# A change to a kernel

A Trainium2 kernel in raw Bass. Each change is traced through the code before it is run; then its result is given, and at the end why.

## The inputs

From the reference program:

~~~python
kernel_name = 'mk_flamingo_gated_d1_seqx_r8_ab9dc0'
~~~

The reference program's inputs, by name, type and shape:

~~~text
x: float32 [64, 64, 128]
ctx_1024: float32 [64, 64, 128]
g_xattn: float32 [1]
g_ffn: float32 [1]
L0_xattn_Wq: float32 [128, 128]
L0_xattn_bq: float32 [128]
L0_xattn_Wk: float32 [128, 128]
L0_xattn_bk: float32 [128]
L0_xattn_Wv: float32 [128, 128]
L0_xattn_bv: float32 [128]
L0_xattn_Wo: float32 [128, 128]
L0_xattn_bo: float32 [128]
L0_ffn_sg: float32 [352, 128]
L0_ffn_su: float32 [352, 128]
L0_ffn_sd: float32 [128, 352]
L0_ffn_rg: float32 [7, 352, 128]
L0_ffn_ru: float32 [7, 352, 128]
L0_ffn_rd: float32 [7, 128, 352]
L0_ffn_wr: float32 [7, 128]
L0_ffn_rb: float32 [7]
~~~

## The kernel

This version passes the check below. Parts that the changes do not touch are left out, as marked.

~~~python
from contextlib import ExitStack
import concourse.bass as bass
from concourse import mybir
F32 = mybir.dt.float32
F32R = mybir.dt.float32r
BF16 = mybir.dt.bfloat16
ALU = mybir.AluOpType
ACT = mybir.ActivationFunctionType
AX = mybir.AxisListType
P = 128
D = 128
B, L = 64, 64
H, DK = 16, 8
U = L // 2
I = 352
E = 8
GB = 8
NG = B // GB
GT = GB * L
NT = GT // P
CH = [(0, 128), (128, 128), (256, 96)]
NC_ = len(CH)
NS = E * NC_
HS = 5
VW = DK + 1
SCORES_AT = {6 + 3 * (b // 2) + b % 2: b for b in range(GB)}
TRANSPOSE_AT = {n + 1: b for n, b in SCORES_AT.items()}
CONTEXT_AT = {9 + 3 * m: m for m in range(NT)}
NORMALISE_AT = {n + 1: m for n, m in CONTEXT_AT.items()}
PROJECT_AT = {n + 2: m for n, m in CONTEXT_AT.items()}
QEXP_AT = {n - 3: b for n, b in SCORES_AT.items()}
BIG = 1e30
EPS = 1e-5
SCALE = float(DK) ** -0.5
def gated_block(nc, x, ctxT, gates, wq, bq, wk, bk, wv, bv, wo, bo, wgu, wd, wrT, rb, out):
    st = ExitStack()
    with st:
        def sb(name, shape, dt=F32):
            return st.enter_context(nc.sbuf_tensor(name, shape, dt))
        def sem(name):
            return st.enter_context(nc.semaphore(name))
        bank = [st.enter_context(nc.psum_tensor(f"bank{i}", [P, 512], F32)) for i in range(8)]
        ident = sb("ident", [P, P])
        quadpick = sb("quadpick", [P, GB, 4, L], BF16)
        picked = sb("picked", [P, GB, 4])
        quadmask = sb("quadmask", [P, 4])
        headsum = sb("headsum", [P, GB, P])
        rowmask = sb("rowmask", [P, 4])
        halfmask = sb("halfmask", [P, 2])
        pick16 = sb("pick16", [16, E, P], F32R)
# ... lines 51 to 53 left out
        bqk = sb("bqk", [P, 2])
# ... lines 55 to 63 left out
        GUW = E * 2 * I
        gu_hi = sb("gu_hi", [P, GUW], F32R)
        gu_lo = sb("gu_lo", [P, GUW], F32R)
        wd_hi = sb("wd_hi", [P, NC_, E * D], F32R)
        wd_lo = sb("wd_lo", [P, NC_, E * D], F32R)
# ... lines 69 to 83 left out
        qsq = xnT
# ... lines 85 to 89 left out
        bias = sb("bias", [P, L])
        seld = sb("seld", [P, 2, L])
        selP = sb("selP", [P, NT, H])
        vblk = sb("vblk", [P, GB * 8, 2, VW])
        mx = sb("mx", [P, 2, 8])
        prob = sb("prob", [P, 2, 8, L])
        pick16f = prob[0:16].rearrange("p s a k -> p (s a k)").rearrange("p (e n) -> p e n", e=E)
        probT = sb("probT", [P, 2, 512])
        vtmp = probT[:, 0].rearrange("p (b d) -> p b d", b=4)
# ... lines 99 to 105 left out
        lg = sb("lg", [P, NT, 7])
        lt = sb("lt", [P, NT, 7])
        oh1 = sb("oh1", [P, NT, 7])
        oh2 = sb("oh2", [P, NT, 7])
        rs = sb("rs", [P, 8, NT])
        W = sb("W", [P, NT, 8])
        W16 = sb("W16", [P, NT, 16])
        whi = sb("whi", [P, NT, 8], F32R)
        WT = sb("WT", [16, GT], F32R)
        work = sb("work", [P, 7168])
        wB = work[:, 0:1024].rearrange("p (s t) -> p s t", s=2)
        acc = work[:, 1024:1536]
        yw = work[:, 1536:2048]
        fin = work[:, 2048:2560].rearrange("p (m d) -> p m d", m=NT)
        x2keep = work[:, 2560:3072].rearrange("p (m d) -> p m d", m=NT)
        tg = work[:, 4096:5120].rearrange("p (s t) -> p s t", s=2)
        ag = work[:, 5120:6144].rearrange("p (s t) -> p s t", s=2)
        hg = work[:, 6144:7168].rearrange("p (s t) -> p s t", s=2)
        h_hi = sb("h_hi", [P, HS, GT], F32R)
        h_lo = sb("h_lo", [P, HS, GT], F32R)
        small_in = sem("small_in")
        wqkv_in = sem("wqkv_in")
        wgt_a_in = sem("wgt_a_in")
        wgt_b_in = sem("wgt_b_in")
        wgt_c_in = sem("wgt_c_in")
        wgt_c2_in = sem("wgt_c2_in")
        c_ident = sem("c_ident")
        c_gp = sem("c_gp")
        c_masks = sem("c_masks")
        c_zero = sem("c_zero")
        c_pick = sem("c_pick")
        rowmask_ok = sem("rowmask_ok")
        pick_ok = sem("pick_ok")
        tgate_ok = sem("tgate_ok")
        tbo_ok = sem("tbo_ok")
        wr_ok = sem("wr_ok")
        wgt_hi = sem("wgt_hi")
        wgt_lo = sem("wgt_lo")
        wgt_c_hi = sem("wgt_c_hi")
        wgt_c_lo = sem("wgt_c_lo")
        x_in = sem("x_in")
        ctx_in = sem("ctx_in")
        out_done = sem("out_done")
# ... lines 149 to 160 left out
        qsq_ok = sem("qsq_ok")
# ... lines 162 to 170 left out
        vtmp_ok = sem("vtmp_ok")
        vblk_ok = sem("vblk_ok")
# ... lines 173 to 195 left out
        lg_ok = sem("lg_ok")
        rt_ok = sem("rt_ok")
        dif_ok = sem("dif_ok")
        edif_ok = sem("edif_ok")
        w_ok = sem("w_ok")
# ... lines 201 to 211 left out
        lo_ok = sem("lo_ok")
# ... lines 213 to 218 left out
        arrived = sem("arrived")
# ... lines 220 to 223 left out
        def meet(eng):
            eng.drain().then_inc(arrived, 1)
            eng.wait_ge(go[eng.engine], 1)
            eng.sem_inc(go[eng.engine], -1)
        def meet_pool(gp):
            gp.drain()
            gp.wait_ge(arrived, 4)
            gp.sem_inc(arrived, -4)
            gp.sem_clear(counted)
            for sem_ in go.values():
                gp.sem_inc(sem_, 1)
        x_v = x.rearrange("(t p) d -> p t d", p=P)
        out_v = out.rearrange("(t p) d -> p t d", p=P)
        @block.sync
        def _(sp):
# ... lines 239 to 261 left out
            for dst, src in ((bqk[:, 0:1], bq.unsqueeze(1)), (bqk[:, 1:2], bk.unsqueeze(1)),
# ... lines 263 to 265 left out
                             (rb_b[:], rb.unsqueeze(0).broadcast_to([P, 7])),
                             (gate_in[:], gates.unsqueeze(0).broadcast_to([P, 2]))):
                sp.dma_start(dst, src).then_inc(small_in, 16)
            half = GUW // 2
            sp.dma_start(work[:, 0:half], wgu[:, 0:half]).then_inc(wgt_a_in, 16)
            sp.dma_start(work[:, half:GUW], wgu[:, half:GUW]).then_inc(wgt_b_in, 16)
            sp.dma_start(work[0:96, GUW:GUW + E * D].rearrange("p (e h) -> p e h", e=E),
                         wd[:, 256:352, :].rearrange("e i h -> i e h")).then_inc(wgt_c2_in, 16)
            next_group(1)
            sp.wait_ge(wgt_hi, 1)
            sp.wait_ge(wgt_lo, 1)
            for c in range(2):
                sp.dma_start(work[:, c * E * D:(c + 1) * E * D].rearrange("p (e h) -> p e h", e=E),
                             wd[:, c * P:(c + 1) * P, :].rearrange("e i h -> i e h")).then_inc(wgt_c_in, 16)
            sp.wait_ge(x_in, 32)
            sp.wait_ge(ctx_in, 64)
            meet(sp)
# ... lines 283 to 299 left out
        def _(gp):
# ... lines 301 to 317 left out
            gp.affine_select(out=pick16f, in_=pick16f, compare_op=ALU.not_equal, fill=1.0, base=-E,
                             pattern=[[-1, E], [0, P]], channel_multiplier=1).then_inc(c_pick, 1)
            def expand_queries(b):
                gp.tensor_tensor(
                    qexp[:, b], q[:, b * L:(b + 1) * L].unsqueeze(1).broadcast_to([P, 4, L]),
                    rowmask[:].unsqueeze(2).broadcast_to([P, 4, L]), ALU.mult).then_inc(qexp_ok, 1)
            def spread_values(hv):
                gp.wait_ge(vtmp_ok, hv + 1)
                for px in range(2):
                    src = vtmp.rearrange("p b (j x c d) -> p (b j) x c d", j=4, x=2, c=2)[:, :, px]
                    dst = vblk[:, hv * 32:hv * 32 + 32, px, 0:DK].rearrange("p (n c) d -> p n c d", c=2)
                    gp.tensor_scalar(dst, src, halfmask[:, px:px + 1], None, ALU.mult).then_inc(vblk_ok, 1)
            def attend(n):
                if n == 0:
                    gp.wait_ge(var_ok, 1)
                    gp.tensor_tensor(rstd[:], ve[:], negh[:], ALU.pow).then_inc(rstd_ok, 1)
                if n == 1:
                    gp.wait_ge(tbo_ok, 1)
                    gp.tensor_tensor(xpb[:], xg[:], tbo[:].unsqueeze(1).broadcast_to([P, NT, D]),
                                     ALU.add).then_inc(xpb_ok, 1)
                if n == 2:
                    gp.wait_ge(q_ok, 1)
                    gp.tensor_tensor(qsq[:], q[:], q[:], ALU.mult).then_inc(qsq_ok, 1)
                    gp.wait_ge(rowmask_ok, 1)
                    gp.wait_ge(c_zero, 8)
                if n in QEXP_AT:
                    expand_queries(QEXP_AT[n])
                if n == 5:
                    spread_values(0)
                if n == 7:
                    spread_values(1)
                if n == 21:
                    gp.wait_ge(var2_ok, 1)
                    gp.tensor_tensor(rstd2[:], ve2[:], negh[:], ALU.pow).then_inc(rstd2_ok, 1)
            def weights_lo():
                half = GUW // 2
                for k in range(2):
                    gp.wait_ge(wgt_hi, k + 1)
                    gp.tensor_tensor(gu_lo[:, k * half:(k + 1) * half], work[:, k * half:(k + 1) * half],
                                     gu_hi[:, k * half:(k + 1) * half].bitcast(F32),
                                     ALU.subtract).then_inc(wgt_lo, 1)
                gp.wait_ge(wgt_c_hi, 1)
                gp.tensor_tensor(wd_lo[0:96, 2], work[0:96, GUW:GUW + E * D], wd_hi[0:96, 2].bitcast(F32),
                                 ALU.subtract).then_inc(wgt_c_lo, 1)
                for c in range(2):
                    gp.wait_ge(wgt_c_hi, c + 2)
                    gp.tensor_tensor(wd_lo[:, c], work[:, c * E * D:(c + 1) * E * D],
                                     wd_hi[:, c].bitcast(F32), ALU.subtract).then_inc(wgt_c_lo, 1)
            def lo_part(n):
                w = CH[n % 3][1]
                gp.wait_ge(hi_ok, n + 1)
                gp.tensor_tensor(h_lo[0:w, n % HS], hg[0:w, n % 2], h_hi[0:w, n % HS].bitcast(F32),
                                 ALU.subtract).then_inc(lo_ok, 1)
            def add_expert(e):
                gp.wait_ge(yw_ok, e + 1)
                if e == 0:
                    gp.tensor_copy(acc, yw).then_inc(acc_ok, 1)
                else:
                    gp.wait_ge(acc_ok, e)
                    gp.tensor_tensor(acc, acc, yw, ALU.add).then_inc(acc_ok, 1)
            def iteration(experts, attention):
                for n in range(NS):
                    if attention and n == 0:
                        attend(0)
                    if experts and n >= 1:
                        lo_part(n - 1)
                    if experts and n % 3 == 2 and n >= 5:
                        add_expert((n - 5) // 3)
                    if attention and n > 0:
                        attend(n)
                if experts:
                    lo_part(NS - 1)
                    add_expert(E - 1)
            iteration(False, True)
            weights_lo()
            meet_pool(gp)
            iteration(True, True)
            meet_pool(gp)
# ... lines 396 to 400 left out
        def _(act):
            act.wait_ge(small_in, 16 * 7)
            act.activation(tgate[:], gate_in[:], ACT.Tanh).then_inc(tgate_ok, 1)
            def weights_hi():
                half = GUW // 2
                for k, arrived in enumerate((wgt_a_in, wgt_b_in)):
                    act.wait_ge(arrived, 16)
                    act.copy(gu_hi[:, k * half:(k + 1) * half],
                             work[:, k * half:(k + 1) * half]).then_inc(wgt_hi, 1)
                act.wait_ge(wgt_c2_in, 16)
                act.copy(wd_hi[0:96, 2], work[0:96, GUW:GUW + E * D]).then_inc(wgt_c_hi, 1)
                act.wait_ge(wgt_c_in, 32)
                for c in range(2):
                    act.copy(wd_hi[:, c], work[:, c * E * D:(c + 1) * E * D]).then_inc(wgt_c_hi, 1)
            def probT_copy(b):
                act.wait_ge(pT_ps, b + 1)
                if b == 0:
                    act.wait_ge(vblk_ok, 4)
                if b >= 2:
                    act.wait_ge(pv_ps, b - 1)
                act.copy(probT[:, b % 2], bank[6][:]).then_inc(pT_ok, 1)
# ... lines 422 to 426 left out
            def round_h(n):
                w = CH[n % 3][1]
                act.wait_ge(h_ok, n + 1)
                if n >= HS:
                    act.wait_ge(y_ps, (n - HS) // 3 + 1)
                act.copy(h_hi[0:w, n % HS], hg[0:w, n % 2]).then_inc(hi_ok, 1)
# ... lines 433 to 438 left out
            def weight_copy(e):
                act.wait_ge(wB_ps, e + 1)
                act.copy(wB[:, e % 2], bank[4][:]).then_inc(wB_ok, 1)
            def attend(n):
                if n == 1:
                    act.wait_ge(xnT_ps, 1)
                    act.copy(xnT[:], bank[5][:]).then_inc(xnT_ok, 1)
                if n == 2:
                    act.wait_ge(q_ps, 1)
                    act.activation(q[:], bank[6][:], ACT.Identity, bias=bqk[:, 0:1]).then_inc(q_ok, 1)
                    act.wait_ge(c_zero, 1)
                    for j in range(4):
                        r = slice(32 * j, 32 * j + 32)
                        act.activation(kquad[r, j], bank[7][r, :], ACT.Identity,
                                       bias=bqk[r, 1:2]).then_inc(k_ok, 1)
            def exponentials(b):
                act.wait_ge(sub_ok, b + 1)
                act.activation(prob[:, b % 2], prob[:, b % 2], ACT.Exp, scale=SCALE).then_inc(exp_ok, 1)
            def iteration(experts, attention):
                for n in range(NS):
# ... lines 459 to 466 left out
                    if experts:
                        if n >= 1:
                            round_h(n - 1)
                        if n == 2:
                            act.wait_ge(wT_ps, 1)
                            act.copy(WT[:], bank[4][0:16, :]).then_inc(wT_ok, 1)
                        if n == 1:
                            act.wait_ge(dif_ok, 1)
                            act.activation(rs[:, 3], rs[:, 2], ACT.Exp).then_inc(edif_ok, 1)
                        if n % 3 == 0 and n >= 3:
                            weight_copy(n // 3 - 1)
                    if attention:
                        attend(n)
                if experts:
                    weight_copy(E - 1)
                    round_h(NS - 1)
                if attention:
                    act.wait_ge(xn2T_ps, 1)
                    if experts:
                        act.wait_ge(u_ps, NS)
                    act.copy(xhi[:], bank[6][:]).then_inc(xhi_ok, 1)
            iteration(False, True)
            weights_hi()
            meet(act)
            iteration(True, True)
            meet(act)
# ... lines 493 to 497 left out
        def _(dve):
# ... lines 499 to 502 left out
            dve.wait_ge(c_zero, 4)
            dve.memset(halfmask[0:64, 0:1], 1.0).then_inc(c_zero, 1)
            dve.memset(halfmask[64:128, 1:2], 1.0).then_inc(c_zero, 1)
            dve.memset(vblk[0:64, :, 0, DK:VW], 1.0).then_inc(c_zero, 1)
            dve.memset(vblk[64:128, :, 1, DK:VW], 1.0).then_inc(c_zero, 1)
            dve.wait_ge(c_ident, 1)
            dve.tensor_reduce(picked[:], ident[:].rearrange("p (b j r) -> p b r j", b=GB, j=4), AX.X,
                              ALU.add).then_inc(c_zero, 1)
            dve.tensor_reduce(quadmask[:], ident[:].rearrange("p (b j r) -> p j b r", b=GB, j=4), AX.XY,
                              ALU.add).then_inc(c_zero, 1)
            dve.wait_ge(c_zero, 10)
            dve.tensor_copy(quadpick[:], picked[:].unsqueeze(3).broadcast_to([P, GB, 4, L])).then_inc(c_zero, 1)
            dve.wait_ge(c_masks, 1)
            dve.tensor_reduce(rowmask[:], headsum[:, 0, 0:H].rearrange("p (j r) -> p r j", r=4), AX.X,
                              ALU.add).then_inc(rowmask_ok, 1)
            dve.wait_ge(c_pick, 1)
            dve.tensor_copy(pick16[:], pick16f).then_inc(pick_ok, 1)
            def first_norm():
                for m in range(NT):
                    i = dve.bn_stats(stats[:, m], xg[:, m])
                i.then_inc(bn_ok, 1)
                dve.wait_ge(bn_ok, 1)
                for m in range(NT):
                    i = dve.bn_aggr(mv[:, m], stats[:, m])
                i.then_inc(mv_ok, 1)
                dve.wait_ge(mv_ok, 1)
                dve.tensor_scalar(ve[:], mv[:, :, 1], EPS, None, ALU.add).then_inc(var_ok, 1)
                dve.wait_ge(rstd_ok, 1)
                for m in range(NT):
                    i = dve.tensor_scalar(xn[:, m], xg[:, m], mv[:, m, 0:1], rstd[:, m:m + 1],
                                          ALU.subtract, ALU.mult)
                i.then_inc(xn_ok, 1)
# ... lines 535 to 605 left out
            def second_norm():
                dve.wait_ge(rstd2_ok, 1)
                for m in range(NT):
                    i = dve.tensor_scalar(xn2[:, m], x2[:, m], mv2[:, m, 0:1], rstd2[:, m:m + 1],
                                          ALU.subtract, ALU.mult)
                i.then_inc(xn2_ok, 1)
            def take_logits():
                dve.tensor_tensor(lg[:], bank[7][:, 0:NT * 8].rearrange("p (m e) -> p m e", e=8)[:, :, 0:7],
                                  rb_b[:].unsqueeze(1).broadcast_to([P, NT, 7]), ALU.add).then_inc(lg_ok, 1)
            def top2():
                k = [0]
                def step(ins):
                    k[0] += 1
                    ins.then_inc(rt_ok, 1)
                    dve.wait_ge(rt_ok, k[0])
                b7 = lambda a: a.unsqueeze(2).broadcast_to([P, NT, 7])
                first = firstof[:].unsqueeze(1).broadcast_to([P, NT, 7])
                m1, m2, dif, edif, den, w1, w2, v = (rs[:, i] for i in range(8))
                dve.wait_ge(lg_ok, 1)
                for top, pick in ((m1, oh1), (m2, oh2)):
                    step(dve.tensor_reduce(top, lg[:], AX.X, ALU.max))
                    step(dve.tensor_tensor(lt[:], lg[:], b7(top), ALU.is_equal))
                    step(dve.tensor_tensor(lt[:], lt[:], first, ALU.mult))
                    step(dve.tensor_reduce(v, lt[:], AX.X, ALU.max))
                    step(dve.tensor_tensor(pick[:], lt[:], b7(v), ALU.is_equal))
                    if pick is oh1:
                        dve.scalar_tensor_tensor(lg[:], oh1[:], -BIG, lg[:], ALU.mult, ALU.add).then_inc(w_ok, 1)
                        dve.wait_ge(w_ok, 1)
                dve.tensor_tensor(dif, m2, m1, ALU.subtract).then_inc(dif_ok, 1)
                dve.wait_ge(edif_ok, 1)
                dve.tensor_scalar(den, edif, 1.0, 2.0, ALU.add, ALU.mult).then_inc(w_ok, 1)
                dve.wait_ge(w_ok, 2)
                dve.reciprocal(w1, den).then_inc(w_ok, 1)
                dve.wait_ge(w_ok, 3)
                dve.tensor_tensor(w2, edif, w1, ALU.mult).then_inc(w_ok, 1)
                dve.tensor_tensor(oh1[:], oh1[:], b7(w1), ALU.mult).then_inc(w_ok, 1)
                dve.wait_ge(w_ok, 5)
                dve.tensor_tensor(oh2[:], oh2[:], b7(w2), ALU.mult).then_inc(w_ok, 1)
                dve.wait_ge(w_ok, 6)
                dve.tensor_tensor(W[:, :, 1:8], oh1[:], oh2[:], ALU.add).then_inc(w_ok, 1)
                dve.wait_ge(w_ok, 7)
                dve.tensor_copy(whi[:], W[:]).then_inc(w_ok, 1)
                dve.wait_ge(w_ok, 8)
                dve.tensor_copy(W16[:, :, 0:8], whi[:].bitcast(F32))
                dve.tensor_tensor(W16[:, :, 8:16], W[:], whi[:].bitcast(F32), ALU.subtract).then_inc(var_w, 1)
            def weigh(e):
                dve.wait_ge(y_ps, e + 1)
                dve.wait_ge(wB_ok, e + 1)
                if e >= 1:
                    dve.wait_ge(acc_ok, e)
                dve.tensor_tensor(yw, bank[4][:], wB[:, e % 2], ALU.mult).then_inc(yw_ok, 1)
# ... lines 657 to 674 left out
            def attend(n):
                if n == 3:
                    choose()
                if n == 4:
                    value_bias(0)
                if n == 5:
                    query_mask()
                if n == 6:
                    value_bias(1)
                if n in SCORES_AT:
                    softmax_shift(SCORES_AT[n])
                if n in PROJECT_AT:
                    residual(PROJECT_AT[n])
                if n == 20:
                    second_var()
                if n == 21:
                    second_norm()
            def iteration(experts, attention, finishing):
                if experts:
                    take_logits()
                for n in range(NS):
                    if attention and n == 0:
                        first_norm()
                    if attention and n in NORMALISE_AT:
                        normalise(NORMALISE_AT[n])
                    if experts:
                        hidden(n)
                        if n == 0:
                            if finishing:
                                finish(1)
                                dve.wait_ge(fin_ok, 1)
                            dve.tensor_copy(x2keep, x2[:]).then_inc(keep_ok, 1)
                            top2()
                        if n % 3 == 2 and n >= 5:
                            weigh((n - 5) // 3)
                    if attention:
                        attend(n)
                if attention:
                    dve.wait_ge(xhi_ok, 1)
                    dve.tensor_tensor(xlo[:], bank[6][:], xhi[:].bitcast(F32), ALU.subtract).then_inc(xlo_ok, 1)
                if experts:
                    weigh(E - 1)
            once()
            dve.wait_ge(x_in, 16)
            iteration(False, True, False)
# ... lines 720 to 728 left out
        def _(pe):
            def values(hv):
                if hv:
                    pe.wait_ge(vtmp_ok, 1)
                else:
                    pe.wait_ge(k_ok, 4)
                for b in range(4):
                    i = pe.matmul(bank[7][:, b * D:(b + 1) * D],
                                  ctx[:, hv * 4 + b].rearrange("p a l -> p (a l)"), wv_sb[:],
                                  start=True, stop=True)
                i.then_inc(v_ps, 1)
# ... lines 740 to 753 left out
            def prob_transposes(b):
                pe.wait_ge(exp_ok, b + 1)
                if b == 0:
                    pe.wait_ge(selP_ok, 2)
                else:
                    pe.wait_ge(pT_ok, b)
                for j in range(4):
                    i = pe.transpose(bank[6][:, j * P:(j + 1) * P],
                                     prob[:, b % 2, 2 * j:2 * j + 2].rearrange("p a k -> p (a k)"), ident[:])
                i.then_inc(pT_ps, 1)
            def context(b):
                pe.wait_ge(pT_ok, b + 1)
                pe.wait_ge(vblk_ok, 2 * (b // 4) + 2)
                if b == 0:
                    pe.wait_ge(vtmp_ok, 2)
                elif b % 2 == 0:
                    pe.wait_ge(x2_ok, b // 2)
                r = slice(64 * (b % 2), 64 * (b % 2) + 64)
                for n in range(8):
                    i = pe.matmul(bank[7][r, n * 2 * VW:(n + 1) * 2 * VW], probT[:, b % 2, n * 64:(n + 1) * 64],
                                  vblk[:, b * 8 + n].rearrange("p x v -> p (x v)"), start=True, stop=True)
                i.then_inc(pv_ps, 1)
# ... lines 776 to 781 left out
            def second_transposes():
                pe.wait_ge(xn2_ok, 1)
                pe.wait_ge(pT_ok, GB)
                for m in range(NT):
                    i = pe.transpose(bank[6][:, m * P:(m + 1) * P], xn2[:, m], ident[:])
                i.then_inc(xn2T_ps, 1)
# ... lines 788 to 799 left out
            def spread_weight(e):
                if e == 0:
                    pe.wait_ge(wT_ok, 1)
                else:
                    pe.wait_ge(yw_ok, e)
                pe.matmul(bank[4][:], pick16[:, e], WT[:], start=True, stop=True).then_inc(wB_ps, 1)
# ... lines 806 to 812 left out
                    for k, (wt, xx) in enumerate(((gu_hi, xhi), (gu_hi, xlo), (gu_lo, xhi))):
                        i = pe.matmul(bank[bk_][0:w, :], wt[:, o:o + w], xx[:], start=k == 0, stop=k == 2)
                    i.then_inc(sem_, 1)
            def down(e):
                pe.wait_ge(lo_ok, 3 * e + 3)
                pe.wait_ge(wB_ok, e + 1)
                for c in range(3):
                    w = CH[c][1]
                    sl = (3 * e + c) % HS
                    for k, (wt, hh) in enumerate(((wd_hi, h_hi), (wd_hi, h_lo), (wd_lo, h_hi))):
                        i = pe.matmul(bank[4][:], wt[0:w, c, e * D:(e + 1) * D], hh[0:w, sl],
                                      start=c == 0 and k == 0, stop=c == 2 and k == 2)
                i.then_inc(y_ps, 1)
# ... lines 826 to 831 left out
            def attend(n):
# ... lines 833 to 848 left out
                if n == 5:
                    pe.wait_ge(seld_ok, 1)
                    pe.transpose(bank[6][:, 0:P], seld[:].rearrange("p a l -> p (a l)"),
                                 ident[:]).then_inc(selT_ps, 1)
                    values(1)
                if n in SCORES_AT:
                    scores(SCORES_AT[n])
                if n in TRANSPOSE_AT:
                    prob_transposes(TRANSPOSE_AT[n])
                if n in CONTEXT_AT:
                    context(2 * CONTEXT_AT[n])
                    context(2 * CONTEXT_AT[n] + 1)
                if n in NORMALISE_AT:
                    ctx_transpose(NORMALISE_AT[n])
                if n in PROJECT_AT:
                    project(PROJECT_AT[n])
            def iteration(experts, attention, finishing):
                for n in range(NS):
                    if experts:
                        gate_up(n)
                        if n == 0 and finishing:
                            sum_transposes(1)
                        if n == 2:
                            if finishing:
                                pe.wait_ge(fin_ok, 1)
                            weight_transposes()
                        if n % 3 == 0 and n >= 3:
                            spread_weight(n // 3 - 1)
                        if n % 3 == 1 and n >= 4:
                            down((n - 4) // 3)
                    if attention:
                        if experts and n == 1:
                            pe.wait_ge(lg_ok, 1)
                        attend(n)
                if attention:
                    second_transposes()
                if experts:
                    spread_weight(E - 1)
                    down(E - 1)
                if attention:
                    logits()
            pe.wait_ge(c_ident, 1)
            pe.wait_ge(c_masks, 1)
            pe.wait_ge(c_zero, 11)
            pe.wait_ge(wqkv_in, 64)
            pe.wait_ge(ctx_in, 32)
            pe.wait_ge(wr_ok, 2)
            iteration(False, True, False)
            meet(pe)
            pe.wait_ge(pick_ok, 1)
            pe.wait_ge(wgt_lo, 2)
            pe.wait_ge(wgt_c_lo, 3)
            iteration(True, True, False)
            meet(pe)
            with pe.Fori(2, NG):
# ... lines 904 to 908 left out
def kernel(**inputs):
# ... lines 910 to 917 left out
    down = np.concatenate([a["L0_ffn_sd"][None], a["L0_ffn_rd"]])
# ... lines 919 to 930 left out
    args = [nc.dram_tensor(f"in_{k}", v.shape, _mybir.dt.from_np(v.dtype), kind="ExternalInput").ap()
            for k, v in arrays.items()]
    y = nc.dram_tensor("out_y", (B * L, D), _mybir.dt.float32, kind="ExternalOutput").ap()
# ... lines 934 to 937 left out
~~~

## The check

Each version is built for the chip and then run in the instruction-level simulator with its race detector on. The run must end, and the outputs must be finite and agree with the reference within bounds. A version can fail by a data race, a semaphore race, a deadlock, NaN or inf, wrong values, a read of memory that it has not written, or a refusal by the build. The simulator fills memory that was never written with NaN and refuses most reads of bytes that still belong to an earlier tile.

## Change 1, to the kernel above

~~~diff
--- before.py
+++ after.py
@@ -21,14 +21,20 @@
 CH = [(0, 128), (128, 128), (256, 96)]
 NC_ = len(CH)
 NS = E * NC_
-HS = 5
+HS = 7
 VW = DK + 1
-SCORES_AT = {6 + 3 * (b // 2) + b % 2: b for b in range(GB)}
+SCORES_AT = {8 + 3 * (b // 2) + b % 2: b for b in range(GB)}
 TRANSPOSE_AT = {n + 1: b for n, b in SCORES_AT.items()}
-CONTEXT_AT = {9 + 3 * m: m for m in range(NT)}
+CONTEXT_AT = {11 + 3 * m: m for m in range(NT)}
 NORMALISE_AT = {n + 1: m for n, m in CONTEXT_AT.items()}
 PROJECT_AT = {n + 2: m for n, m in CONTEXT_AT.items()}
 QEXP_AT = {n - 3: b for n, b in SCORES_AT.items()}
+DOWN_AT = {7: 0, 9: 1, **{3 * e + 4: e for e in range(2, E - 1)}}
+SPREAD_AT = {n - 1: e for n, e in DOWN_AT.items()}
+WEIGH_AT = {n + 1: e for n, e in DOWN_AT.items()}
+WT_AT = 6
+GUP = 4
+SPLIT_AT = {8 + 2 * k: k for k in range(GUP + NC_)}
 BIG = 1e30
 EPS = 1e-5
 SCALE = float(DK) ** -0.5
@@ -112,23 +118,19 @@
         W16 = sb("W16", [P, NT, 16])
         whi = sb("whi", [P, NT, 8], F32R)
         WT = sb("WT", [16, GT], F32R)
-        work = sb("work", [P, 7168])
+        work = sb("work", [P, 6144])
         wB = work[:, 0:1024].rearrange("p (s t) -> p s t", s=2)
         acc = work[:, 1024:1536]
         yw = work[:, 1536:2048]
         fin = work[:, 2048:2560].rearrange("p (m d) -> p m d", m=NT)
         x2keep = work[:, 2560:3072].rearrange("p (m d) -> p m d", m=NT)
-        tg = work[:, 4096:5120].rearrange("p (s t) -> p s t", s=2)
-        ag = work[:, 5120:6144].rearrange("p (s t) -> p s t", s=2)
-        hg = work[:, 6144:7168].rearrange("p (s t) -> p s t", s=2)
+        tg = work[:, 3072:4096].rearrange("p (s t) -> p s t", s=2)
+        ag = work[:, 4096:5120].rearrange("p (s t) -> p s t", s=2)
+        hg = work[:, 5120:6144].rearrange("p (s t) -> p s t", s=2)
         h_hi = sb("h_hi", [P, HS, GT], F32R)
         h_lo = sb("h_lo", [P, HS, GT], F32R)
         small_in = sem("small_in")
         wqkv_in = sem("wqkv_in")
-        wgt_a_in = sem("wgt_a_in")
-        wgt_b_in = sem("wgt_b_in")
-        wgt_c_in = sem("wgt_c_in")
-        wgt_c2_in = sem("wgt_c2_in")
         c_ident = sem("c_ident")
         c_gp = sem("c_gp")
         c_masks = sem("c_masks")
@@ -139,10 +141,10 @@
         tgate_ok = sem("tgate_ok")
         tbo_ok = sem("tbo_ok")
         wr_ok = sem("wr_ok")
+        gu_in = [sem(f"gu_in{k}") for k in range(GUP)]
+        wd_in = [sem(f"wd_in{c}") for c in range(NC_)]
         wgt_hi = sem("wgt_hi")
         wgt_lo = sem("wgt_lo")
-        wgt_c_hi = sem("wgt_c_hi")
-        wgt_c_lo = sem("wgt_c_lo")
         x_in = sem("x_in")
         ctx_in = sem("ctx_in")
         out_done = sem("out_done")
@@ -232,6 +234,16 @@
             gp.sem_clear(counted)
             for sem_ in go.values():
                 gp.sem_inc(sem_, 1)
+        def raw_weights(k):
+            w = GUW // GUP
+            if k < GUP:
+                return work[:, k * w:(k + 1) * w]
+            c = k - GUP
+            return work[0:CH[c][1], c * w:c * w + E * D]
+        def split_weights(k, gate_up, down):
+            if k < GUP:
+                return gate_up[:, k * GUW // GUP:(k + 1) * GUW // GUP]
+            return down[0:CH[k - GUP][1], k - GUP]
         x_v = x.rearrange("(t p) d -> p t d", p=P)
         out_v = out.rearrange("(t p) d -> p t d", p=P)
         @block.sync
@@ -266,17 +278,13 @@
                              (rb_b[:], rb.unsqueeze(0).broadcast_to([P, 7])),
                              (gate_in[:], gates.unsqueeze(0).broadcast_to([P, 2]))):
                 sp.dma_start(dst, src).then_inc(small_in, 16)
-            half = GUW // 2
-            sp.dma_start(work[:, 0:half], wgu[:, 0:half]).then_inc(wgt_a_in, 16)
-            sp.dma_start(work[:, half:GUW], wgu[:, half:GUW]).then_inc(wgt_b_in, 16)
-            sp.dma_start(work[0:96, GUW:GUW + E * D].rearrange("p (e h) -> p e h", e=E),
-                         wd[:, 256:352, :].rearrange("e i h -> i e h")).then_inc(wgt_c2_in, 16)
+            for k in range(GUP):
+                sp.dma_start(raw_weights(k), wgu[:, k * GUW // GUP:(k + 1) * GUW // GUP]).then_inc(gu_in[k], 16)
             next_group(1)
-            sp.wait_ge(wgt_hi, 1)
-            sp.wait_ge(wgt_lo, 1)
-            for c in range(2):
-                sp.dma_start(work[:, c * E * D:(c + 1) * E * D].rearrange("p (e h) -> p e h", e=E),
-                             wd[:, c * P:(c + 1) * P, :].rearrange("e i h -> i e h")).then_inc(wgt_c_in, 16)
+            for c, (c0, w) in enumerate(CH):
+                sp.wait_ge(wgt_lo, c + 1)
+                sp.dma_start(raw_weights(GUP + c).rearrange("p (e h) -> p e h", e=E),
+                             wd[:, c0:c0 + w, :].rearrange("e i h -> i e h")).then_inc(wd_in[c], 16)
             sp.wait_ge(x_in, 32)
             sp.wait_ge(ctx_in, 64)
             meet(sp)
@@ -321,12 +329,6 @@
                 gp.tensor_tensor(
                     qexp[:, b], q[:, b * L:(b + 1) * L].unsqueeze(1).broadcast_to([P, 4, L]),
                     rowmask[:].unsqueeze(2).broadcast_to([P, 4, L]), ALU.mult).then_inc(qexp_ok, 1)
-            def spread_values(hv):
-                gp.wait_ge(vtmp_ok, hv + 1)
-                for px in range(2):
-                    src = vtmp.rearrange("p b (j x c d) -> p (b j) x c d", j=4, x=2, c=2)[:, :, px]
-                    dst = vblk[:, hv * 32:hv * 32 + 32, px, 0:DK].rearrange("p (n c) d -> p n c d", c=2)
-                    gp.tensor_scalar(dst, src, halfmask[:, px:px + 1], None, ALU.mult).then_inc(vblk_ok, 1)
             def attend(n):
                 if n == 0:
                     gp.wait_ge(var_ok, 1)
@@ -337,32 +339,16 @@
                                      ALU.add).then_inc(xpb_ok, 1)
                 if n == 2:
                     gp.wait_ge(q_ok, 1)
-                    gp.tensor_tensor(qsq[:], q[:], q[:], ALU.mult).then_inc(qsq_ok, 1)
                     gp.wait_ge(rowmask_ok, 1)
-                    gp.wait_ge(c_zero, 8)
                 if n in QEXP_AT:
                     expand_queries(QEXP_AT[n])
-                if n == 5:
-                    spread_values(0)
-                if n == 7:
-                    spread_values(1)
-                if n == 21:
+                if n == 22:
                     gp.wait_ge(var2_ok, 1)
                     gp.tensor_tensor(rstd2[:], ve2[:], negh[:], ALU.pow).then_inc(rstd2_ok, 1)
-            def weights_lo():
-                half = GUW // 2
-                for k in range(2):
-                    gp.wait_ge(wgt_hi, k + 1)
-                    gp.tensor_tensor(gu_lo[:, k * half:(k + 1) * half], work[:, k * half:(k + 1) * half],
-                                     gu_hi[:, k * half:(k + 1) * half].bitcast(F32),
-                                     ALU.subtract).then_inc(wgt_lo, 1)
-                gp.wait_ge(wgt_c_hi, 1)
-                gp.tensor_tensor(wd_lo[0:96, 2], work[0:96, GUW:GUW + E * D], wd_hi[0:96, 2].bitcast(F32),
-                                 ALU.subtract).then_inc(wgt_c_lo, 1)
-                for c in range(2):
-                    gp.wait_ge(wgt_c_hi, c + 2)
-                    gp.tensor_tensor(wd_lo[:, c], work[:, c * E * D:(c + 1) * E * D],
-                                     wd_hi[:, c].bitcast(F32), ALU.subtract).then_inc(wgt_c_lo, 1)
+            def weights_lo(k):
+                gp.wait_ge(wgt_hi, k + 1)
+                gp.tensor_tensor(split_weights(k, gu_lo, wd_lo), raw_weights(k),
+                                 split_weights(k, gu_hi, wd_hi).bitcast(F32), ALU.subtract).then_inc(wgt_lo, 1)
             def lo_part(n):
                 w = CH[n % 3][1]
                 gp.wait_ge(hi_ok, n + 1)
@@ -381,15 +367,16 @@
                         attend(0)
                     if experts and n >= 1:
                         lo_part(n - 1)
-                    if experts and n % 3 == 2 and n >= 5:
-                        add_expert((n - 5) // 3)
+                    if experts and n in WEIGH_AT:
+                        add_expert(WEIGH_AT[n])
                     if attention and n > 0:
                         attend(n)
+                    if not experts and n in SPLIT_AT:
+                        weights_lo(SPLIT_AT[n])
                 if experts:
                     lo_part(NS - 1)
                     add_expert(E - 1)
             iteration(False, True)
-            weights_lo()
             meet_pool(gp)
             iteration(True, True)
             meet_pool(gp)
@@ -401,17 +388,15 @@
         def _(act):
             act.wait_ge(small_in, 16 * 7)
             act.activation(tgate[:], gate_in[:], ACT.Tanh).then_inc(tgate_ok, 1)
-            def weights_hi():
-                half = GUW // 2
-                for k, arrived in enumerate((wgt_a_in, wgt_b_in)):
-                    act.wait_ge(arrived, 16)
-                    act.copy(gu_hi[:, k * half:(k + 1) * half],
-                             work[:, k * half:(k + 1) * half]).then_inc(wgt_hi, 1)
-                act.wait_ge(wgt_c2_in, 16)
-                act.copy(wd_hi[0:96, 2], work[0:96, GUW:GUW + E * D]).then_inc(wgt_c_hi, 1)
-                act.wait_ge(wgt_c_in, 32)
-                for c in range(2):
-                    act.copy(wd_hi[:, c], work[:, c * E * D:(c + 1) * E * D]).then_inc(wgt_c_hi, 1)
+            def weights_hi(k):
+                act.wait_ge(gu_in[k] if k < GUP else wd_in[k - GUP], 16)
+                act.copy(split_weights(k, gu_hi, wd_hi), raw_weights(k)).then_inc(wgt_hi, 1)
+            def spread_values(hv):
+                act.wait_ge(vtmp_ok, hv + 1)
+                for px in range(2):
+                    src = vtmp.rearrange("p b (j x c d) -> p (b j) x c d", j=4, x=2, c=2)[:, :, px]
+                    dst = vblk[:, hv * 32:hv * 32 + 32, px, 0:DK].rearrange("p (n c) d -> p n c d", c=2)
+                    act.activation(dst, src, ACT.Copy, scale=halfmask[:, px:px + 1]).then_inc(vblk_ok, 1)
             def probT_copy(b):
                 act.wait_ge(pT_ps, b + 1)
                 if b == 0:
@@ -446,11 +431,16 @@
                 if n == 2:
                     act.wait_ge(q_ps, 1)
                     act.activation(q[:], bank[6][:], ACT.Identity, bias=bqk[:, 0:1]).then_inc(q_ok, 1)
+                    act.activation(qsq[:], bank[6][:], ACT.Square, bias=bqk[:, 0:1]).then_inc(qsq_ok, 1)
                     act.wait_ge(c_zero, 1)
                     for j in range(4):
                         r = slice(32 * j, 32 * j + 32)
                         act.activation(kquad[r, j], bank[7][r, :], ACT.Identity,
                                        bias=bqk[r, 1:2]).then_inc(k_ok, 1)
+                if n == 5:
+                    spread_values(0)
+                if n == 7:
+                    spread_values(1)
             def exponentials(b):
                 act.wait_ge(sub_ok, b + 1)
                 act.activation(prob[:, b % 2], prob[:, b % 2], ACT.Exp, scale=SCALE).then_inc(exp_ok, 1)
@@ -467,26 +457,27 @@
                     if experts:
                         if n >= 1:
                             round_h(n - 1)
-                        if n == 2:
+                        if n == WT_AT:
                             act.wait_ge(wT_ps, 1)
                             act.copy(WT[:], bank[4][0:16, :]).then_inc(wT_ok, 1)
-                        if n == 1:
+                        if n == 4:
                             act.wait_ge(dif_ok, 1)
                             act.activation(rs[:, 3], rs[:, 2], ACT.Exp).then_inc(edif_ok, 1)
-                        if n % 3 == 0 and n >= 3:
-                            weight_copy(n // 3 - 1)
+                        if n in SPREAD_AT:
+                            weight_copy(SPREAD_AT[n])
                     if attention:
                         attend(n)
+                    if not experts and n in SPLIT_AT:
+                        weights_hi(SPLIT_AT[n])
                 if experts:
+                    round_h(NS - 1)
                     weight_copy(E - 1)
-                    round_h(NS - 1)
                 if attention:
                     act.wait_ge(xn2T_ps, 1)
                     if experts:
                         act.wait_ge(u_ps, NS)
                     act.copy(xhi[:], bank[6][:]).then_inc(xhi_ok, 1)
             iteration(False, True)
-            weights_hi()
             meet(act)
             iteration(True, True)
             meet(act)
@@ -505,19 +496,20 @@
             dve.memset(halfmask[64:128, 1:2], 1.0).then_inc(c_zero, 1)
             dve.memset(vblk[0:64, :, 0, DK:VW], 1.0).then_inc(c_zero, 1)
             dve.memset(vblk[64:128, :, 1, DK:VW], 1.0).then_inc(c_zero, 1)
-            dve.wait_ge(c_ident, 1)
-            dve.tensor_reduce(picked[:], ident[:].rearrange("p (b j r) -> p b r j", b=GB, j=4), AX.X,
-                              ALU.add).then_inc(c_zero, 1)
-            dve.tensor_reduce(quadmask[:], ident[:].rearrange("p (b j r) -> p j b r", b=GB, j=4), AX.XY,
-                              ALU.add).then_inc(c_zero, 1)
-            dve.wait_ge(c_zero, 10)
-            dve.tensor_copy(quadpick[:], picked[:].unsqueeze(3).broadcast_to([P, GB, 4, L])).then_inc(c_zero, 1)
-            dve.wait_ge(c_masks, 1)
-            dve.tensor_reduce(rowmask[:], headsum[:, 0, 0:H].rearrange("p (j r) -> p r j", r=4), AX.X,
-                              ALU.add).then_inc(rowmask_ok, 1)
-            dve.wait_ge(c_pick, 1)
-            dve.tensor_copy(pick16[:], pick16f).then_inc(pick_ok, 1)
-            def first_norm():
+            def masks():
+                dve.wait_ge(c_ident, 1)
+                dve.tensor_reduce(picked[:], ident[:].rearrange("p (b j r) -> p b r j", b=GB, j=4), AX.X,
+                                  ALU.add).then_inc(c_zero, 1)
+                dve.tensor_reduce(quadmask[:], ident[:].rearrange("p (b j r) -> p j b r", b=GB, j=4), AX.XY,
+                                  ALU.add).then_inc(c_zero, 1)
+                dve.wait_ge(c_zero, 10)
+                dve.tensor_copy(quadpick[:], picked[:].unsqueeze(3).broadcast_to([P, GB, 4, L])).then_inc(c_zero, 1)
+                dve.wait_ge(c_masks, 1)
+                dve.tensor_reduce(rowmask[:], headsum[:, 0, 0:H].rearrange("p (j r) -> p r j", r=4), AX.X,
+                                  ALU.add).then_inc(rowmask_ok, 1)
+                dve.wait_ge(c_pick, 1)
+                dve.tensor_copy(pick16[:], pick16f).then_inc(pick_ok, 1)
+            def first_stats():
                 for m in range(NT):
                     i = dve.bn_stats(stats[:, m], xg[:, m])
                 i.then_inc(bn_ok, 1)
@@ -527,6 +519,7 @@
                 i.then_inc(mv_ok, 1)
                 dve.wait_ge(mv_ok, 1)
                 dve.tensor_scalar(ve[:], mv[:, :, 1], EPS, None, ALU.add).then_inc(var_ok, 1)
+            def first_norm():
                 dve.wait_ge(rstd_ok, 1)
                 for m in range(NT):
                     i = dve.tensor_scalar(xn[:, m], xg[:, m], mv[:, m, 0:1], rstd[:, m:m + 1],
@@ -612,40 +605,40 @@
             def take_logits():
                 dve.tensor_tensor(lg[:], bank[7][:, 0:NT * 8].rearrange("p (m e) -> p m e", e=8)[:, :, 0:7],
                                   rb_b[:].unsqueeze(1).broadcast_to([P, NT, 7]), ALU.add).then_inc(lg_ok, 1)
-            def top2():
-                k = [0]
-                def step(ins):
-                    k[0] += 1
+            b7 = lambda a: a.unsqueeze(2).broadcast_to([P, NT, 7])
+            m1, m2, dif, edif, den, w1, w2, v = (rs[:, i] for i in range(8))
+            def pick_expert(top, pick, k):
+                def step(i, ins):
                     ins.then_inc(rt_ok, 1)
-                    dve.wait_ge(rt_ok, k[0])
-                b7 = lambda a: a.unsqueeze(2).broadcast_to([P, NT, 7])
+                    dve.wait_ge(rt_ok, 5 * k + i)
                 first = firstof[:].unsqueeze(1).broadcast_to([P, NT, 7])
-                m1, m2, dif, edif, den, w1, w2, v = (rs[:, i] for i in range(8))
-                dve.wait_ge(lg_ok, 1)
-                for top, pick in ((m1, oh1), (m2, oh2)):
-                    step(dve.tensor_reduce(top, lg[:], AX.X, ALU.max))
-                    step(dve.tensor_tensor(lt[:], lg[:], b7(top), ALU.is_equal))
-                    step(dve.tensor_tensor(lt[:], lt[:], first, ALU.mult))
-                    step(dve.tensor_reduce(v, lt[:], AX.X, ALU.max))
-                    step(dve.tensor_tensor(pick[:], lt[:], b7(v), ALU.is_equal))
-                    if pick is oh1:
-                        dve.scalar_tensor_tensor(lg[:], oh1[:], -BIG, lg[:], ALU.mult, ALU.add).then_inc(w_ok, 1)
-                        dve.wait_ge(w_ok, 1)
+                dve.wait_ge(lg_ok, k + 1)
+                step(1, dve.tensor_reduce(top, lg[:], AX.X, ALU.max))
+                step(2, dve.tensor_tensor(lt[:], lg[:], b7(top), ALU.is_equal))
+                step(3, dve.tensor_tensor(lt[:], lt[:], first, ALU.mult))
+                step(4, dve.tensor_reduce(v, lt[:], AX.X, ALU.max))
+                step(5, dve.tensor_tensor(pick[:], lt[:], b7(v), ALU.is_equal))
+            def first_expert():
+                pick_expert(m1, oh1, 0)
+                dve.scalar_tensor_tensor(lg[:], oh1[:], -BIG, lg[:], ALU.mult, ALU.add).then_inc(lg_ok, 1)
+            def second_expert():
+                pick_expert(m2, oh2, 1)
                 dve.tensor_tensor(dif, m2, m1, ALU.subtract).then_inc(dif_ok, 1)
+            def expert_weights():
                 dve.wait_ge(edif_ok, 1)
                 dve.tensor_scalar(den, edif, 1.0, 2.0, ALU.add, ALU.mult).then_inc(w_ok, 1)
+                dve.wait_ge(w_ok, 1)
+                dve.reciprocal(w1, den).then_inc(w_ok, 1)
                 dve.wait_ge(w_ok, 2)
-                dve.reciprocal(w1, den).then_inc(w_ok, 1)
-                dve.wait_ge(w_ok, 3)
                 dve.tensor_tensor(w2, edif, w1, ALU.mult).then_inc(w_ok, 1)
                 dve.tensor_tensor(oh1[:], oh1[:], b7(w1), ALU.mult).then_inc(w_ok, 1)
+                dve.wait_ge(w_ok, 4)
+                dve.tensor_tensor(oh2[:], oh2[:], b7(w2), ALU.mult).then_inc(w_ok, 1)
                 dve.wait_ge(w_ok, 5)
-                dve.tensor_tensor(oh2[:], oh2[:], b7(w2), ALU.mult).then_inc(w_ok, 1)
+                dve.tensor_tensor(W[:, :, 1:8], oh1[:], oh2[:], ALU.add).then_inc(w_ok, 1)
                 dve.wait_ge(w_ok, 6)
-                dve.tensor_tensor(W[:, :, 1:8], oh1[:], oh2[:], ALU.add).then_inc(w_ok, 1)
+                dve.tensor_copy(whi[:], W[:]).then_inc(w_ok, 1)
                 dve.wait_ge(w_ok, 7)
-                dve.tensor_copy(whi[:], W[:]).then_inc(w_ok, 1)
-                dve.wait_ge(w_ok, 8)
                 dve.tensor_copy(W16[:, :, 0:8], whi[:].bitcast(F32))
                 dve.tensor_tensor(W16[:, :, 8:16], W[:], whi[:].bitcast(F32), ALU.subtract).then_inc(var_w, 1)
             def weigh(e):
@@ -685,35 +678,46 @@
                     softmax_shift(SCORES_AT[n])
                 if n in PROJECT_AT:
                     residual(PROJECT_AT[n])
-                if n == 20:
+                if n == 22:
                     second_var()
-                if n == 21:
-                    second_norm()
             def iteration(experts, attention, finishing):
                 if experts:
                     take_logits()
                 for n in range(NS):
                     if attention and n == 0:
-                        first_norm()
+                        first_stats()
                     if attention and n in NORMALISE_AT:
                         normalise(NORMALISE_AT[n])
                     if experts:
+                        if n in WEIGH_AT:
+                            weigh(WEIGH_AT[n])
+                        if attention and n == NS - 1:
+                            second_norm()
                         hidden(n)
-                        if n == 0:
+                        if n == 1:
                             if finishing:
                                 finish(1)
                                 dve.wait_ge(fin_ok, 1)
                             dve.tensor_copy(x2keep, x2[:]).then_inc(keep_ok, 1)
-                            top2()
-                        if n % 3 == 2 and n >= 5:
-                            weigh((n - 5) // 3)
+                        if n == 2:
+                            first_expert()
+                        if n == 4:
+                            second_expert()
+                        if n == 5:
+                            expert_weights()
+                    elif n == NS - 1:
+                        second_norm()
+                    if attention and n == 0:
+                        first_norm()
                     if attention:
+                        if not experts and n == 1:
+                            masks()
                         attend(n)
+                if experts:
+                    weigh(E - 1)
                 if attention:
                     dve.wait_ge(xhi_ok, 1)
                     dve.tensor_tensor(xlo[:], bank[6][:], xhi[:].bitcast(F32), ALU.subtract).then_inc(xlo_ok, 1)
-                if experts:
-                    weigh(E - 1)
             once()
             dve.wait_ge(x_in, 16)
             iteration(False, True, False)
@@ -813,10 +817,12 @@
                     for k, (wt, xx) in enumerate(((gu_hi, xhi), (gu_hi, xlo), (gu_lo, xhi))):
                         i = pe.matmul(bank[bk_][0:w, :], wt[:, o:o + w], xx[:], start=k == 0, stop=k == 2)
                     i.then_inc(sem_, 1)
-            def down(e):
-                pe.wait_ge(lo_ok, 3 * e + 3)
+            def down(e, between=None):
                 pe.wait_ge(wB_ok, e + 1)
                 for c in range(3):
+                    pe.wait_ge(lo_ok, 3 * e + c + 1)
+                    if between is not None and c == 2:
+                        between()
                     w = CH[c][1]
                     sl = (3 * e + c) % HS
                     for k, (wt, hh) in enumerate(((wd_hi, h_hi), (wd_hi, h_lo), (wd_lo, h_hi))):
@@ -853,8 +859,6 @@
                     values(1)
                 if n in SCORES_AT:
                     scores(SCORES_AT[n])
-                if n in TRANSPOSE_AT:
-                    prob_transposes(TRANSPOSE_AT[n])
                 if n in CONTEXT_AT:
                     context(2 * CONTEXT_AT[n])
                     context(2 * CONTEXT_AT[n] + 1)
@@ -862,42 +866,46 @@
                     ctx_transpose(NORMALISE_AT[n])
                 if n in PROJECT_AT:
                     project(PROJECT_AT[n])
+                if n in TRANSPOSE_AT:
+                    prob_transposes(TRANSPOSE_AT[n])
             def iteration(experts, attention, finishing):
                 for n in range(NS):
                     if experts:
                         gate_up(n)
                         if n == 0 and finishing:
                             sum_transposes(1)
-                        if n == 2:
+                        if n == WT_AT:
                             if finishing:
                                 pe.wait_ge(fin_ok, 1)
                             weight_transposes()
-                        if n % 3 == 0 and n >= 3:
-                            spread_weight(n // 3 - 1)
-                        if n % 3 == 1 and n >= 4:
-                            down((n - 4) // 3)
+                        if n in SPREAD_AT:
+                            spread_weight(SPREAD_AT[n])
+                        if n in DOWN_AT:
+                            down(DOWN_AT[n])
                     if attention:
                         if experts and n == 1:
                             pe.wait_ge(lg_ok, 1)
+                        if not experts:
+                            if n == 3:
+                                pe.wait_ge(c_masks, 1)
+                            if n == 8:
+                                pe.wait_ge(c_zero, 11)
                         attend(n)
-                if attention:
-                    second_transposes()
                 if experts:
                     spread_weight(E - 1)
-                    down(E - 1)
+                    down(E - 1, second_transposes if attention else None)
+                elif attention:
+                    second_transposes()
                 if attention:
                     logits()
             pe.wait_ge(c_ident, 1)
-            pe.wait_ge(c_masks, 1)
-            pe.wait_ge(c_zero, 11)
             pe.wait_ge(wqkv_in, 64)
             pe.wait_ge(ctx_in, 32)
             pe.wait_ge(wr_ok, 2)
             iteration(False, True, False)
             meet(pe)
             pe.wait_ge(pick_ok, 1)
-            pe.wait_ge(wgt_lo, 2)
-            pe.wait_ge(wgt_c_lo, 3)
+            pe.wait_ge(wgt_lo, GUP + NC_)
             iteration(True, True, False)
             meet(pe)
             with pe.Fori(2, NG):
~~~

### Trace

**Step 1. The hunks in order.**
- Constants: `HS` goes 5 to 7. `SCORES_AT` and `CONTEXT_AT` shift by 2. New tables `DOWN_AT`, `SPREAD_AT`, `WEIGH_AT`, `WT_AT`, `SPLIT_AT`, `GUP`.
- `work` shrinks to 6144 columns; `tg`, `ag`, `hg` move down. `h_hi`/`h_lo` gain two slots.
- Semaphores `gu_in[4]` and `wd_in[3]` replace four input semaphores; `wgt_c_hi`/`wgt_c_lo` go.
- `raw_weights`, `split_weights`: seven weight pieces.
- SP: four wgu loads, then three wd loads gated by `wgt_lo`.
- Pool: loses `spread_values` and `qsq`; `weights_lo(k)` and `add_expert` follow tables; `rstd2` moves to n=22.
- ACT: `weights_hi(k)`, `spread_values`, a Square for `qsq`, later `WT` copy and router exponential, `weight_copy` by `SPREAD_AT`.
- DVE: `masks()` leaves `once`; the norm and the top-2 are split; `lg_ok` is raised twice; `weigh` comes before `hidden`; the tail is reordered.
- PE: `down` waits per chunk; transposes follow project; spread and down follow tables; waits on `c_masks` and `c_zero` move.

**Step 2. `work` bytes and the weight pieces.** `GUW = 8*2*352 = 5632`, so a piece is 1408 columns and k=3 ends at 5632, below 6144. Down piece c sits at `c*1408` for 1024 columns; c=2 ends at 3840. Can a wd load overwrite a gate/up piece still being read? Piece c lies inside gate/up piece c, and SP has `sp.wait_ge(wgt_lo, c + 1)`. The Pool subtraction behind that count itself waited for `wgt_hi >= c+1`, so both readers are finished. Shapes match on both sides: `[w, 1024]`. The views `tg` 3072-4096, `ag` 4096-5120 and `hg` 5120-6144 are disjoint from one another and from `x2keep`, which ends at 3072.

**Step 3. Weight splitting inside the first iteration.** ACT runs `weights_hi(4)` at n=16, waiting `wd_in[0]`. That needs `wgt_lo >= 1`, from Pool at n=8, which needs `weights_hi(0)`, ACT at n=8. SP passes `next_group(1)` first; its body is left out, so what it waits on cannot be stated. The printed part has no cycle. PE waits `wgt_lo >= 7`, which is 4+3 increments.

**Step 4. `spread_values` on ACT.** Is `halfmask` written before ACT reads it, now that Pool's wait on `c_zero` 8 is gone? DVE writes it in `once`, then `masks()` at n=1 does `dve.wait_ge(c_zero, 10)`, which takes in those memsets. `value_bias(0)` runs on DVE at n=4, and ACT waits on `vtmp_ok` at n=5. `vtmp_ok`'s raise is in unprinted lines, but the printed call order puts it after that wait. An activation with a `[P,1]` scale operand is legal, as the Trainium skill's ScalarE page gives scale as an immediate or a per-partition pointer.

**Step 5. `qsq`.** ACT writes `qsq`, an alias of `xnT`, after `q_ps >= 1`. The `kquad` activations read `bank[7]` under the same wait alone, so that count has to cover the k matmul too. The PE lines that raise it are left out.

**Step 6. Router counts.** `lg_ok` goes 1 from `take_logits`, 2 from `first_expert`; `pick_expert` waits 1 and then 2. `rt_ok` runs 1..5 and 6..10. `w_ok`: den 1, w1 2, w2 3, oh1 4, oh2 5, W 6, whi 7, each wait equal to the count at that point. ACT's exponential at n=4 waits `dif_ok`, raised by DVE at n=4; DVE waits `edif_ok` at n=5. That order holds.

**Step 7. The expert tables by hand.** `E-1 = 7`, so `range(2, 7)` gives e=2..6 at `3*e+4`.
- `DOWN_AT` = {7:0, 9:1, 10:2, 13:3, 16:4, 19:5, 22:6}
- `SPREAD_AT` = {6:0, 8:1, 9:2, 12:3, 15:4, 18:5, 21:6}
- `WEIGH_AT` = {8:0, 10:1, 11:2, 14:3, 17:4, 20:5, 23:6}

Trip n=9 has both a spread (e=2) and a down (e=1). That is the only key the first two tables share.

**Step 8. Trips n=6 to n=8 on the bank 4 chain.** PE n=6: `weight_transposes`, then `spread_weight(0)` waiting `wT_ok` 1, which ACT gives at n=6; `weight_copy(0)` follows. PE n=7: `down(0)` waits `wB_ok` 1 and `lo_ok` 1..3, then raises `y_ps` to 1. DVE n=8: `weigh(0)` waits `y_ps` 1 and `wB_ok` 1, then `yw_ok` is 1. PE n=8: `spread_weight(1)` waits `yw_ok` 1, met. ACT n=8: `round_h(7)` waits `y_ps` `(7-7)//3+1 = 1`, met, then `weight_copy(1)` raises `wB_ok` to 2. This stretch moves.

**Step 9. Trip n=9 on PE.** The body is `gate_up(9)`, then

`if n in SPREAD_AT: spread_weight(SPREAD_AT[n])`, with `SPREAD_AT[9] = 2`,

and only afterwards `if n in DOWN_AT: down(DOWN_AT[n])`, with `DOWN_AT[9] = 1`.

`spread_weight(2)` takes the else branch: `pe.wait_ge(yw_ok, e)`, that is `yw_ok >= 2`. Who raises it to 2? The printed source is `weigh(1)` on DVE, n=10, which begins `dve.wait_ge(y_ps, e + 1)`, that is `y_ps >= 2`. `y_ps` reaches 2 at the end of `down(1)`, which stands behind the blocked wait in PE's own instruction stream. The cycle is PE wait on `yw_ok` 2, then DVE wait on `y_ps` 2, then PE `down(1)`.

**Step 10. Could something release it?** Could `yw_ok` carry a count from before? The first iteration runs with `experts` False, so no `weigh` has executed; it enters the second iteration at 0. Could PE pass the wait? The Trainium skill's TensorE page lets weight loads be pulled ahead of in-flight matmuls but keeps matmuls in program order, and a wait in the stream holds what follows it. Was the old table different? Old trips put spread e at `3e+3` and down e at `3e+4`, so down(1) at n=7 preceded spread(2) at n=9. The squeezed early schedule put down(1) at 9 and spread(2) also at 9, reversing them.

**Step 11. Remaining places.** Slot reuse with `HS=7`: `round_h(10)` waits `y_ps` 2, freeing slot 3 of expert 1, the right expert. `round_h(23)` waits 6, expert 5, right. `second_var` at n=22 follows `residual(3)` at `PROJECT_AT` 22; `second_norm` at n=23 follows Pool's `rstd2` at 22. Contexts at n=11 need `pT_ok` 2, from transposes at 9 and 10. The PE wait for `c_zero` 11 comes before the first scores at n=8. None of these yields an earlier failure from the printed lines.

**Step 12. Weighing.** The n=9 inversion is met in the second iteration on every schedule: PE waits for `yw_ok` 2 while the only printed way to get there lies behind it. Left-out lines in `next_group` and the attention helpers leave some room for an earlier fault, but nothing printed points to one. The forecast is a hang.

Verdict before the run: it deadlocks (chance of passing: 3 in 100).

### Result

The version deadlocked.

~~~text
DeadlockException: Deadlock detected!
simulate(): machine quiescent with 11 timeline(s) still parked — deadlock:
  Core 0: PE waits for DVE, DVE waits for PE.
  The program has branches, so an instruction said to be still to come may never run.
  Core 0: PE is stuck at I-2721 (Matmult, kernel.py:809): yw_ok (Sem189) is 1 and must be >= 2. DVE I-1528 (TensorTensor, kernel.py:649) would add 1, but comes 3 instructions after I-1522, where DVE is stuck; 22 more instructions would add to it.
  Core 0: DVE is stuck at I-1522 (TensorReduce, kernel.py:590): s_ps (Sem148) is 1 and must be >= 2. PE I-2740 (Matmult, kernel.py:755) would add 1, but comes 15 instructions after I-2721, where PE is stuck; 14 more instructions would add to it.
  Core 0: ACT is stuck at I-649 (TensorCopy, kernel.py:426): wB_ps (Sem179) is 2 and must be >= 3. PE I-2721 (Matmult, kernel.py:809) would add 1, but PE is stuck at it; 21 more instructions would add to it.
  Core 0: PL is stuck at I-249 (TensorTensor, kernel.py:355): hi_ok (Sem186) is 9 and must be >= 10. ACT I-660 (TensorCopy,
~~~

## Trying a fix

Step 9 found the inversion: PE's `yw_ok` 1 of 2 is `spread_weight(2)`. The message's DVE parks earlier, at trip 9's `s_ps` 1 of 2, with `scores(1)` also behind PE. Swapping PE's two calls would therefore not suffice; spread 2 must move to trip 10.

~~~diff
--- before.py
+++ after.py
@@ -30,5 +30,5 @@
 PROJECT_AT = {n + 2: m for n, m in CONTEXT_AT.items()}
 QEXP_AT = {n - 3: b for n, b in SCORES_AT.items()}
-DOWN_AT = {7: 0, 9: 1, **{3 * e + 4: e for e in range(2, E - 1)}}
+DOWN_AT = {7: 0, 9: 1, 11: 2, **{3 * e + 4: e for e in range(3, E - 1)}}
 SPREAD_AT = {n - 1: e for n, e in DOWN_AT.items()}
 WEIGH_AT = {n + 1: e for n, e in DOWN_AT.items()}
~~~

Expert 2 now spreads at 10, goes down at 11 and is weighed at 12. PE finishes `down(1)` and `scores(1)` in trip 9, so DVE reaches `weigh(1)`. `spread_weight(3)` at 12 meets `weigh(2)` as `spread_weight(1)` meets `weigh(0)` at 8. `round_h(13)` needs `y_ps` 3, available from trip 11. Counts and space stay unchanged. The left-out helpers and a later fault hidden by this hang remain the risk. Chance of passing: 85 in 100.

The patched version passed the check.

The pass confirms that moving expert 2's spread and down one trip later cures the hang; the patched version was not run on a chip. The kernel before the change also had expert 2's spread at 9 and its down at 10; change 1 moved `down(1)` from 7 to 9. The patch keeps that move and sets expert 2 behind it. "Must move to trip 10" is too strong: with the tables kept, `down(1)` first and `spread_weight(2)` behind `attend(9)` would also break both printed cycles. That placing was not tried.

## Why change 1 failed

The rule comes from the code: an increment cannot be reached if it stands in its engine's own stream behind a wait that depends on it, also through another engine's earlier helpers. Before the change, down e stood two trips ahead of spread e+1.

A chip would hang too: in the Trainium skill, the TensorE page keeps matmuls in program order and calls VectorE's queue strict FIFO, and the page Debugging Trainium Hangs names unsatisfiable semaphore waits as a cause.

The trace in hindsight. The forecast was right. Steps 7 and 9 decided it.

Step 9 is false in "then DVE wait on `y_ps` 2": DVE stops earlier, in `softmax_shift(1)` of trip 9. The `y_ps` link is a real second cycle that the failing run does not reach.

Step 5 is false in "under the same wait alone": `act.wait_ge(c_zero, 1)` also stands before the `kquad` activations.

Steps 1 and 4 are false where they place the mask lines and the `halfmask` memsets in `once`: in the printed code both stood directly in the body of the DVE block, ahead of the call `once()`, and the change wraps only the mask lines in `masks()`. The order that step 4 rests on still holds.

Steps 3, 4 and 5 rested partly on left-out lines (`next_group`, `value_bias`, the k matmuls). The patched version keeps those lines and passed, so they hid no fault that the check sees.

To carry over. When per-trip tables for chained steps are changed, list for each trip the engine's order of wait and increment, and check that no wait stands before the same engine's step that leads to its count. Follow every helper the other engine runs before that count, not only the direct producer.
